# Sharing the 5x5 depthwise positional convolution between TensorE and GpSimd for images 1 to 7

A Trainium2 kernel in raw Bass, reviewed for correctness before it was run.

## The reference

~~~python
import numpy as np
import jax
import jax.numpy as jnp
def _softmax(x, axis=-1):
    return jax.nn.softmax(x, axis=axis)
def _gelu(x):
    return jax.nn.gelu(x, approximate=True)
def _silu(x):
    return jax.nn.silu(x)
def _sigmoid(x):
    return jax.nn.sigmoid(x)
def _layernorm(x, axis=-1, eps=1e-05):
    m = jnp.mean(x, axis=axis, keepdims=True)
    v = jnp.var(x, axis=axis, keepdims=True)
    return (x - m) / jnp.sqrt(v + eps)
def _scatter_add(tgt, idx, src, axis=0):
    return tgt.at[idx].add(src)
def _segment_sum(src, seg, n):
    return jax.ops.segment_sum(src, seg, n)
kernel_name = 'mk_conv_attn_hybrid_d2_conv_nchw256_r2_cb2fa0'
def setup_inputs(seed: int=0):
    np.random.seed(seed)
    _w = jnp.asarray
    def _rec_inputs():
        import jax
        import jax.numpy as jnp
        _gk = jax.random.key(seed)
        x = 7.22e-05 + 1 * jax.random.normal(jax.random.fold_in(_gk, 1), (8, 128, 32, 32), jnp.float32)
        return x
    x = _rec_inputs()
    def _L0_conv_setup():
        import jax, jax.numpy as jnp
        import numpy as np
        DIM = 128
        QK = 128
        HEADS = 8
        NWIN = 16
        TOPK = 4
        MLP_RATIO = 4
        SCALE = QK ** (-0.5)
        def _dwconv(x, w, b, pad):
            out = jax.lax.conv_general_dilated(x, w, (1, 1), [(pad, pad), (pad, pad)], feature_group_count=x.shape[1], dimension_numbers=('NCHW', 'OIHW', 'NCHW'))
            return out + b[None, :, None, None]
        def _bra(x, wq, gq, bq, wkv, gkv, bkv, w_lepe, b_lepe):
            N, C, H, W = x.shape
            j = i = NWIN
            h, w_ = (H // j, W // i)
            p2, w2 = (j * i, h * w_)
            xh = x.transpose(0, 2, 3, 1)
            xw = xh.reshape(N, j, h, i, w_, C).transpose(0, 1, 3, 2, 4, 5).reshape(N, p2, h, w_, C)
            q = xw @ wq.T * gq + bq
            kv = xw @ wkv.T * gkv + bkv
            q_pix = q.reshape(N, p2, w2, QK)
            kv_pix = kv.reshape(N, p2, w2, QK + C)
            q_win = q.mean((2, 3))
            k_win = kv[..., :QK].mean((2, 3))
            v_img = kv[..., QK:].reshape(N, j, i, h, w_, C).transpose(0, 1, 3, 2, 4, 5).reshape(N, H, W, C)
            lepe = _dwconv(v_img.transpose(0, 3, 1, 2), w_lepe, b_lepe, 2).transpose(0, 2, 3, 1)
            qd = jax.lax.stop_gradient(q_win)
            kd = jax.lax.stop_gradient(k_win)
            logit = qd * SCALE @ kd.transpose(0, 2, 1)
            _, r_idx = jax.lax.top_k(logit, TOPK)
            kv_sel = jax.vmap(lambda kvp, idx: kvp[idx])(kv_pix, r_idx)
            ch_k, ch_v = (QK // HEADS, C // HEADS)
            k_sel = kv_sel[..., :QK].reshape(N, p2, TOPK * w2, HEADS, ch_k).transpose(0, 1, 3, 2, 4)
            v_sel = kv_sel[..., QK:].reshape(N, p2, TOPK * w2, HEADS, ch_v).transpose(0, 1, 3, 2, 4)
            qh = q_pix.reshape(N, p2, w2, HEADS, ch_k).transpose(0, 1, 3, 2, 4)
            attn = jax.nn.softmax(jnp.einsum('npmqc,npmkc->npmqk', qh * SCALE, k_sel), axis=-1)
            out = jnp.einsum('npmqk,npmkc->npmqc', attn, v_sel)
            out = out.transpose(0, 1, 3, 2, 4).reshape(N, j, i, h, w_, C)
            out = out.transpose(0, 1, 3, 2, 4, 5).reshape(N, H, W, C)
            out = out + lepe
            return out.transpose(0, 3, 1, 2)
        key = jax.random.key(seed)
        ks = jax.random.split(key, 8)
        p = lambda k, shp: jax.random.normal(k, shp, jnp.float32) * 0.02
        hid = MLP_RATIO * DIM
        return {'x': jax.random.normal(ks[0], (8, DIM, 32, 32), jnp.float32), 'wq': p(ks[1], (QK, DIM)), 'gq': jnp.ones((QK,), jnp.float32), 'bq': jnp.zeros((QK,), jnp.float32), 'wkv': p(ks[2], (QK + DIM, DIM)), 'gkv': jnp.ones((QK + DIM,), jnp.float32), 'bkv': jnp.zeros((QK + DIM,), jnp.float32), 'w_lepe': p(ks[3], (DIM, 1, 5, 5)), 'b_lepe': jnp.zeros((DIM,), jnp.float32), 'w_fc1': p(ks[4], (hid, DIM)), 'g_fc1': jnp.ones((hid,), jnp.float32), 'b_fc1': jnp.zeros((hid,), jnp.float32), 'w_dw': p(ks[5], (hid, 1, 3, 3)), 'b_dw': jnp.zeros((hid,), jnp.float32), 'w_fc2': p(ks[6], (DIM, hid)), 'g_fc2': jnp.ones((DIM,), jnp.float32), 'b_fc2': jnp.zeros((DIM,), jnp.float32)}
    _L0_conv_all = _L0_conv_setup()
    _L0_conv_in = {k: v for k, v in _L0_conv_all.items() if k in ('wq', 'gq', 'bq', 'wkv', 'gkv', 'bkv', 'w_lepe', 'b_lepe', 'w_fc1', 'g_fc1', 'b_fc1', 'w_dw', 'b_dw', 'w_fc2', 'g_fc2', 'b_fc2')}
    del _L0_conv_all
    def _L1_attn_setup():
        import jax, jax.numpy as jnp
        import numpy as np
        N_HEADS = 4
        key = jax.random.key(seed)
        B, S, D = (4, 1024, 128)
        ks = jax.random.split(key, 9)
        sd = 1.0 / np.sqrt(D)
        return {'x': jax.random.normal(ks[0], (B, S, D), jnp.float32), 'Wq': jax.random.normal(ks[1], (D, D), jnp.float32) * sd, 'bq': jax.random.normal(ks[2], (D,), jnp.float32) * 0.02, 'Wk': jax.random.normal(ks[3], (D, D), jnp.float32) * sd, 'bk': jax.random.normal(ks[4], (D,), jnp.float32) * 0.02, 'Wv': jax.random.normal(ks[5], (D, D), jnp.float32) * sd, 'bv': jax.random.normal(ks[6], (D,), jnp.float32) * 0.02, 'Wo': jax.random.normal(ks[7], (D, D), jnp.float32) * sd, 'bo': jax.random.normal(ks[8], (D,), jnp.float32) * 0.02}
    _L1_attn_all = _L1_attn_setup()
    _L1_attn_in = {k: v for k, v in _L1_attn_all.items() if k in ('Wq', 'bq', 'Wk', 'bk', 'Wv', 'bv', 'Wo', 'bo')}
    del _L1_attn_all
    def _L1_ffn_setup():
        import jax, jax.numpy as jnp
        import numpy as np
        NUM_EXPERTS = 8
        TOP_K = 2
        B, S, D = (8, 4096, 128)
        def _moe(tokens, router_w, w1, b1, w2, b2):
            N = tokens.shape[0]
            E = router_w.shape[0]
            logits = tokens.astype(jnp.float32) @ router_w.astype(jnp.float32).T
            probs = jax.nn.softmax(logits, axis=-1)
            rw, re = jax.lax.top_k(probs, TOP_K)
            if TOP_K > 1:
                rw = rw / jnp.maximum(rw.sum(-1, keepdims=True), 1e-12)
            rw = rw.astype(tokens.dtype)
            combine = jnp.zeros((N, E), tokens.dtype).at[jnp.arange(N)[:, None], re].set(rw)
            out = tokens
            for e in range(E):
                h = jax.nn.gelu(tokens @ w1[e] + b1[e], approximate=False)
                y = h @ w2[e] + b2[e]
                out = out + combine[:, e:e + 1] * y
            return out
        key = jax.random.key(seed)
        ks = jax.random.split(key, 4)
        scale = 1.0 / np.sqrt(D).astype(np.float32)
        return {'input_embeddings': jax.random.normal(ks[0], (B, S, D), jnp.float32), 'router_w': jax.random.normal(ks[1], (NUM_EXPERTS, D), jnp.float32) * scale, 'w1': jax.random.normal(ks[2], (NUM_EXPERTS, D, D), jnp.float32) * scale, 'b1': jnp.zeros((NUM_EXPERTS, D), jnp.float32), 'w2': jax.random.normal(ks[3], (NUM_EXPERTS, D, D), jnp.float32) * scale, 'b2': jnp.zeros((NUM_EXPERTS, D), jnp.float32)}
    _L1_ffn_all = _L1_ffn_setup()
    _L1_ffn_in = {k: v for k, v in _L1_ffn_all.items() if k in ('router_w', 'w1', 'b1', 'w2', 'b2')}
    del _L1_ffn_all
    return {'x': x, 'L0_conv_wq': _L0_conv_in['wq'], 'L0_conv_gq': _L0_conv_in['gq'], 'L0_conv_bq': _L0_conv_in['bq'], 'L0_conv_wkv': _L0_conv_in['wkv'], 'L0_conv_gkv': _L0_conv_in['gkv'], 'L0_conv_bkv': _L0_conv_in['bkv'], 'L0_conv_w_lepe': _L0_conv_in['w_lepe'], 'L0_conv_b_lepe': _L0_conv_in['b_lepe'], 'L0_conv_w_fc1': _L0_conv_in['w_fc1'], 'L0_conv_g_fc1': _L0_conv_in['g_fc1'], 'L0_conv_b_fc1': _L0_conv_in['b_fc1'], 'L0_conv_w_dw': _L0_conv_in['w_dw'], 'L0_conv_b_dw': _L0_conv_in['b_dw'], 'L0_conv_w_fc2': _L0_conv_in['w_fc2'], 'L0_conv_g_fc2': _L0_conv_in['g_fc2'], 'L0_conv_b_fc2': _L0_conv_in['b_fc2'], 'L1_attn_Wq': _L1_attn_in['Wq'], 'L1_attn_bq': _L1_attn_in['bq'], 'L1_attn_Wk': _L1_attn_in['Wk'], 'L1_attn_bk': _L1_attn_in['bk'], 'L1_attn_Wv': _L1_attn_in['Wv'], 'L1_attn_bv': _L1_attn_in['bv'], 'L1_attn_Wo': _L1_attn_in['Wo'], 'L1_attn_bo': _L1_attn_in['bo'], 'L1_ffn_router_w': _L1_ffn_in['router_w'], 'L1_ffn_w1': _L1_ffn_in['w1'], 'L1_ffn_b1': _L1_ffn_in['b1'], 'L1_ffn_w2': _L1_ffn_in['w2'], 'L1_ffn_b2': _L1_ffn_in['b2']}
def reference(x, L0_conv_wq, L0_conv_gq, L0_conv_bq, L0_conv_wkv, L0_conv_gkv, L0_conv_bkv, L0_conv_w_lepe, L0_conv_b_lepe, L0_conv_w_fc1, L0_conv_g_fc1, L0_conv_b_fc1, L0_conv_w_dw, L0_conv_b_dw, L0_conv_w_fc2, L0_conv_g_fc2, L0_conv_b_fc2, L1_attn_Wq, L1_attn_bq, L1_attn_Wk, L1_attn_bk, L1_attn_Wv, L1_attn_bv, L1_attn_Wo, L1_attn_bo, L1_ffn_router_w, L1_ffn_w1, L1_ffn_b1, L1_ffn_w2, L1_ffn_b2):
    import jax
    import jax.numpy as jnp
    def _L0_conv_ref(x, wq, gq, bq, wkv, gkv, bkv, w_lepe, b_lepe, w_fc1, g_fc1, b_fc1, w_dw, b_dw, w_fc2, g_fc2, b_fc2):
        import jax, jax.numpy as jnp
        import numpy as np
        DIM = 128
        QK = 128
        HEADS = 8
        NWIN = 16
        TOPK = 4
        MLP_RATIO = 4
        SCALE = QK ** (-0.5)
        def _dwconv(x, w, b, pad):
            out = jax.lax.conv_general_dilated(x, w, (1, 1), [(pad, pad), (pad, pad)], feature_group_count=x.shape[1], dimension_numbers=('NCHW', 'OIHW', 'NCHW'))
            return out + b[None, :, None, None]
        def _bra(x, wq, gq, bq, wkv, gkv, bkv, w_lepe, b_lepe):
            N, C, H, W = x.shape
            j = i = NWIN
            h, w_ = (H // j, W // i)
            p2, w2 = (j * i, h * w_)
            xh = x.transpose(0, 2, 3, 1)
            xw = xh.reshape(N, j, h, i, w_, C).transpose(0, 1, 3, 2, 4, 5).reshape(N, p2, h, w_, C)
            q = xw @ wq.T * gq + bq
            kv = xw @ wkv.T * gkv + bkv
            q_pix = q.reshape(N, p2, w2, QK)
            kv_pix = kv.reshape(N, p2, w2, QK + C)
            q_win = q.mean((2, 3))
            k_win = kv[..., :QK].mean((2, 3))
            v_img = kv[..., QK:].reshape(N, j, i, h, w_, C).transpose(0, 1, 3, 2, 4, 5).reshape(N, H, W, C)
            lepe = _dwconv(v_img.transpose(0, 3, 1, 2), w_lepe, b_lepe, 2).transpose(0, 2, 3, 1)
            qd = jax.lax.stop_gradient(q_win)
            kd = jax.lax.stop_gradient(k_win)
            logit = qd * SCALE @ kd.transpose(0, 2, 1)
            _, r_idx = jax.lax.top_k(logit, TOPK)
            kv_sel = jax.vmap(lambda kvp, idx: kvp[idx])(kv_pix, r_idx)
            ch_k, ch_v = (QK // HEADS, C // HEADS)
            k_sel = kv_sel[..., :QK].reshape(N, p2, TOPK * w2, HEADS, ch_k).transpose(0, 1, 3, 2, 4)
            v_sel = kv_sel[..., QK:].reshape(N, p2, TOPK * w2, HEADS, ch_v).transpose(0, 1, 3, 2, 4)
            qh = q_pix.reshape(N, p2, w2, HEADS, ch_k).transpose(0, 1, 3, 2, 4)
            attn = jax.nn.softmax(jnp.einsum('npmqc,npmkc->npmqk', qh * SCALE, k_sel), axis=-1)
            out = jnp.einsum('npmqk,npmkc->npmqc', attn, v_sel)
            out = out.transpose(0, 1, 3, 2, 4).reshape(N, j, i, h, w_, C)
            out = out.transpose(0, 1, 3, 2, 4, 5).reshape(N, H, W, C)
            out = out + lepe
            return out.transpose(0, 3, 1, 2)
        x = x + _bra(x, wq, gq, bq, wkv, gkv, bkv, w_lepe, b_lepe)
        h1 = jnp.einsum('nchw,dc->ndhw', x, w_fc1) * g_fc1[None, :, None, None] + b_fc1[None, :, None, None]
        h1 = jax.nn.relu(_dwconv(h1, w_dw, b_dw, 1))
        h2 = jnp.einsum('nchw,dc->ndhw', h1, w_fc2) * g_fc2[None, :, None, None] + b_fc2[None, :, None, None]
        return x + h2
    def _L1_attn_ref(x, Wq, bq, Wk, bk, Wv, bv, Wo, bo):
        import jax, jax.numpy as jnp
        import numpy as np
        N_HEADS = 4
        B, S, D = x.shape
        H = N_HEADS
        W = D // H
        def heads(t):
            return t.reshape(B, S, H, W).transpose(0, 2, 1, 3)
        q = heads(x @ Wq + bq)
        k = heads(x @ Wk + bk)
        v = heads(x @ Wv + bv)
        scores = jnp.einsum('bhqw,bhkw->bhqk', q, k) / jnp.sqrt(jnp.float32(W))
        i = jnp.arange(S, dtype=jnp.float32)
        mask = (S - jnp.abs(i[:, None] - i[None, :])) / S
        scores = jax.nn.softmax(scores * mask, axis=-1)
        h = jnp.einsum('bhqk,bhkw->bhqw', scores, v)
        h = h.transpose(0, 2, 1, 3).reshape(B, S, D)
        return h @ Wo + bo
    def _L1_ffn_ref(input_embeddings, router_w, w1, b1, w2, b2):
        import jax, jax.numpy as jnp
        import numpy as np
        NUM_EXPERTS = 8
        TOP_K = 2
        B, S, D = (8, 4096, 128)
        def _moe(tokens, router_w, w1, b1, w2, b2):
            N = tokens.shape[0]
            E = router_w.shape[0]
            logits = tokens.astype(jnp.float32) @ router_w.astype(jnp.float32).T
            probs = jax.nn.softmax(logits, axis=-1)
            rw, re = jax.lax.top_k(probs, TOP_K)
            if TOP_K > 1:
                rw = rw / jnp.maximum(rw.sum(-1, keepdims=True), 1e-12)
            rw = rw.astype(tokens.dtype)
            combine = jnp.zeros((N, E), tokens.dtype).at[jnp.arange(N)[:, None], re].set(rw)
            out = tokens
            for e in range(E):
                h = jax.nn.gelu(tokens @ w1[e] + b1[e], approximate=False)
                y = h @ w2[e] + b2[e]
                out = out + combine[:, e:e + 1] * y
            return out
        b, s, d = input_embeddings.shape
        tokens = input_embeddings.reshape(b * s, d)
        return _moe(tokens, router_w, w1, b1, w2, b2).reshape(b, s, d)
    def _gn(v, G=32, eps=1e-05):
        B_, C_, H_, W_ = v.shape
        g = v.reshape(B_, G, C_ // G, H_, W_)
        m = jnp.mean(g, axis=(2, 3, 4), keepdims=True)
        s = jnp.var(g, axis=(2, 3, 4), keepdims=True)
        return ((g - m) / jnp.sqrt(s + eps)).reshape(v.shape)
    def _ln_c(v, eps=1e-06):
        m = jnp.mean(v, axis=1, keepdims=True)
        s = jnp.var(v, axis=1, keepdims=True)
        return (v - m) / jnp.sqrt(s + eps)
    def _ln_t(v, eps=1e-05):
        m = jnp.mean(v, axis=-1, keepdims=True)
        s = jnp.var(v, axis=-1, keepdims=True)
        return (v - m) / jnp.sqrt(s + eps)
    def _to_tokens(v):
        B_, C_, H_, W_ = v.shape
        return v.reshape(B_, C_, H_ * W_).transpose(0, 2, 1)
    def _from_tokens(t, like):
        B_, C_, H_, W_ = like.shape
        return t.transpose(0, 2, 1).reshape(B_, C_, H_, W_)
    x = _L0_conv_ref(x, L0_conv_wq, L0_conv_gq, L0_conv_bq, L0_conv_wkv, L0_conv_gkv, L0_conv_bkv, L0_conv_w_lepe, L0_conv_b_lepe, L0_conv_w_fc1, L0_conv_g_fc1, L0_conv_b_fc1, L0_conv_w_dw, L0_conv_b_dw, L0_conv_w_fc2, L0_conv_g_fc2, L0_conv_b_fc2)
    t = _to_tokens(x)
    t = t + _L1_attn_ref(_ln_t(t), L1_attn_Wq, L1_attn_bq, L1_attn_Wk, L1_attn_bk, L1_attn_Wv, L1_attn_bv, L1_attn_Wo, L1_attn_bo)
    t = t + _L1_ffn_ref(_ln_t(t), L1_ffn_router_w, L1_ffn_w1, L1_ffn_b1, L1_ffn_w2, L1_ffn_b2)
    x = _from_tokens(t, x)
    return x
_drawn_inputs = setup_inputs
def setup_inputs(seed=0):
    import zlib
    import numpy as np
    out = dict(_drawn_inputs(seed))
    spreads = {'L0_conv_gq': (1.0, 0.2),
     'L0_conv_bq': (0.0, 0.1),
     'L0_conv_gkv': (1.0, 0.2),
     'L0_conv_bkv': (0.0, 0.1),
     'L0_conv_b_lepe': (0.0, 0.1),
     'L0_conv_g_fc1': (1.0, 0.6),
     'L0_conv_b_fc1': (0.0, 0.739),
     'L0_conv_b_dw': (0.0, 0.1),
     'L0_conv_g_fc2': (1.0, 0.6),
     'L0_conv_b_fc2': (0.0, 0.1),
     'L1_ffn_b1': (0.0, 0.323),
     'L1_ffn_b2': (0.0, 0.1)}
    factors = {'L0_conv_w_fc1': 5.1, 'L0_conv_w_dw': 4.712, 'L1_attn_bq': 24.251, 'L1_attn_bk': 172.119}
    for name, (base, spread) in spreads.items():
        noise = np.random.default_rng([zlib.crc32(name.encode()), seed]).standard_normal(out[name].shape)
        drawn = base * np.exp(spread * noise) if base else spread * noise
        out[name] = jnp.asarray(drawn.astype(out[name].dtype))
    for name, factor in factors.items():
        out[name] = (out[name] * factor).astype(out[name].dtype)
    return out
~~~

## The kernel before

This version passed the check below.

Parts that the change does not touch are left out, as marked.

~~~python
from contextlib import ExitStack
import concourse.bass as bass
from concourse import mybir
F32 = mybir.dt.float32
F32R = mybir.dt.float32r
U32 = mybir.dt.uint32
ALU = mybir.AluOpType
ACT = mybir.ActivationFunctionType
AX = mybir.AxisListType
IMAGES, C, SIDE = 8, 128, 32
TOK = SIDE * SIDE
HALF = TOK // 2
WIN_SIDE = SIDE // 2
WINS = WIN_SIDE * WIN_SIDE
WTILES = WINS // 128
PX = 4
SLOTS = 4
KEYS = SLOTS * PX
HEADS_A, CH_A = 8, 16
SCALE_A = float(C) ** -0.5
LSIDE = SIDE + 4
TAPS5 = 25
GROUPS = 4
MSIDE = SIDE + 2
QUADS = GROUPS * 4
PAIRS = GROUPS // 2
TAPS3 = 9
DIAGONALS = QUADS * 3
WEIGHT_DMAS = 2 + 4 * (3 + 1) + 4 * (1 + PAIRS)
HEADS_C, CH_C = 4, 32
TT = TOK // 128
UNITS = TT * HEADS_C
AHEAD = 3
P_BUFFERS = AHEAD
PROJECTED = 21
TURNED_BUFFERS = 2 * HEADS_C
LN_EPS = 1e-5
TABLES = 6
EXPERTS = 8
BAND = 2 * TOK - 128
SECTIONS = [("wqkv", 384), ("qkv_bias", 384), ("fc1", 512), ("fc2", 512), ("attn_q", 384), ("attn_k", 384),
# ... lines 42 to 47 left out
COLUMN = {}
# ... lines 49 to 52 left out
PACKED = _at
# ... lines 54 to 82 left out
ROUTED = ["windows", "logits"] + [("qkv", t, p) for t in range(WTILES) for p in range(PX)] + [("v", 0), ("v", 1)]
LEPE = [("lepe", b) for b in range(2)]
RING_A = ImageRing([(name, 0) for name in ROUTED],
# ... lines 86 to 102 left out
NEXT_IMAGE = 4
def main_order():
    order = [("dw", 0, 0), ("dw", 0, 1), ("fc1", 2), ("fc1", 3), ("dw", 1, 0), ("dw", 1, 1)]
    order += ["fc2", ("centred", 0, 0), ("centred", 0, 1), ("var", 0, 0), ("var", 0, 1),
              ("rstd", 0, 0), ("rstd", 0, 1), "v"]
    for h in range(HEADS_C):
        order.append(("q", h))
# ... lines 110 to 114 left out
    for u in range(UNITS):
        if u > 0:
            order.append(("turned", u))
        if u + AHEAD < UNITS:
            order.append(("scores", u + AHEAD))
        order += {PROJECTED: [("wo", 0)], PROJECTED + 3: [("centred", 1, 0)]}.get(u, [])
    order += [("var", 1, 0), ("wo", 1), ("centred", 1, 1), ("rstd", 1, 0), ("var", 1, 1), ("rstd", 1, 1),
              "router", ("hidden", 0), "start", "combine", ("hidden", 1)]
    for e in range(EXPERTS):
        order.append(("expert", e))
        if e + 2 < EXPERTS:
            order.append(("hidden", e + 2))
        if e in (NEXT_IMAGE, NEXT_IMAGE + 1):
            order.append(("fc1", e - NEXT_IMAGE))
    return order
ORDER_B = main_order()
RING_B = EarlyRing(ORDER_B, [("fc1", 0), ("fc1", 1)], 3)
PROJECTIONS_AFTER = {"router": [(0, 0)], "combine": [(0, 1), (0, 2)], ("hidden", 1): [(0, 3), (1, 0)],
                     "start completed": [(1, 1), (1, 2)], ("expert", 0): [(1, 3)]}
LEPE_PASSES = 2
LEPE_GROUPS = [(a, tap) for a in range(LEPE_PASSES) for tap in range(TAPS5 + 1)]
LEPE_BEFORE = {("dw", 0, 0): 12, ("dw", 1, 0): 8, "fc2": 10, ("centred", 0, 0): 6, ("var", 0, 0): 5, ("rstd", 0, 0): 6, "v": 5}
LEPE_DMAS = 16
VALUE_STEPS = 5 * PX
LINKS_A1 = 20
LINKS_A2 = 14
EARLY_STEPS = 8
LATE_STEPS = 2
LINKS_B = 67 - 4 - TT
def hybrid_layers(nc, x, x_by_window, packed, gains, out, table):
    with ExitStack() as ctx:
        def sb(name, shape, dt=F32):
            return ctx.enter_context(nc.sbuf_tensor(name, shape, dt))
        def sem(name):
            return ctx.enter_context(nc.semaphore(name))
        W = sb("W", [128, PACKED])
        def w(name, a=0, b=None):
            at, width = COLUMN[name]
            return W[:, at + a:at + (width if b is None else b)]
        def col(name, i=0):
            return w(name, i, i + 1)
        X = sb("X", [128, TOK])
        Q = sb("Q", [128, WTILES, PX, C])
        KV = sb("KV", [128, WTILES, PX, 2 * C])
        V_PAD = sb("V_PAD", [128, LSIDE, LSIDE])
        KVSEL = sb("KVSEL", [128, WTILES, KEYS, 2 * C])
        PROD = sb("PROD", [128, KEYS * C])
        S = [sb("S", [128, PX, KEYS, HEADS_A])[:],
             KVSEL[:, 0, :, 0:PX * HEADS_A].rearrange("p k (q h) -> p q k h", q=PX)]
        SUMS = sb("SUMS", [128, WTILES, 2, PX * HEADS_A])
        TOP = sb("TOP", [128, WTILES, 8])
        CHOSEN = sb("CHOSEN", [128, WTILES, 8], U32)
        XLEPE = sb("XLEPE", [128, TOK])
        X_SUM4, QWIN, KWIN = (PROD[:, i * WINS:(i + 1) * WINS] for i in range(3))
        PRODUCTS = [KV[:, i].rearrange("p x c -> p (x c)") for i in range(2)]
        IMAGE_0_PROD = KV[:].rearrange("p t x c -> p (t x c)")
        TAPS = PROD[:, 512:512 + GROUPS * TAPS3].rearrange("p (g dx dy) -> p g dx dy", g=GROUPS, dx=3)
        DW_STAGE = PROD[:, 576:576 + QUADS].rearrange("p (q g) -> p q g", q=4)
        FC1_STAGE = PROD[:, 1024:1024 + 128 * GROUPS].rearrange("p (g q c) -> p g q c", g=GROUPS, q=4)
        XR = sb("XR", [128, TOK])
        DIAG = sb("DIAG", [128, GROUPS * TAPS3, 32])
        early_taps = COLUMN["fc2"][1] // 32
        LEPE_DIAG = [w("fc2").rearrange("p (k c) -> p k c", c=32),
                     sb("LEPE_DIAG", [128, TAPS5 - early_taps, 32])[:]]
        FC2 = sb("FC2", [128, PAIRS * 4, C])
        FC1_COLS = sb("FC1_COLS", [128, 2 * GROUPS])
        DW_COLS = sb("DW_COLS", [128, 4, PAIRS])
        STACKED = sb("STACKED", [128, 2 * HEADS_C * TOK])
        QS = STACKED[:, 0:HEADS_C * TOK].rearrange("p (h n) -> p h n", h=HEADS_C)
        KS = STACKED[:, HEADS_C * TOK:2 * HEADS_C * TOK].rearrange("p (h n) -> p h n", h=HEADS_C)
        H1_PAD = sb("H1_PAD", [128, 2, MSIDE, MSIDE])
        STD = sb("STD", [128, 2, TT // 2])
        PT = sb("PT", [128, TURNED_BUFFERS, TT, 128])
        H2 = PT[:, 0:GROUPS].rearrange("p g t q -> p (g t q)").rearrange("p (a q n) -> p a q n", a=PAIRS, q=4)
        TN = sb("TN", [128, TOK])
        SQ = sb("SQ", [128, TOK])
        ATT = SQ
        V = sb("V", [128, TT, C])
        P = sb("P", [128, P_BUFFERS, TOK])
        HG = P
        LEPE_OUT = P[:, 2]
        UNUSED = sb("UNUSED", [128, 1])
        NEGMAX = sb("NEGMAX", [128, P_BUFFERS, 2])
        L = sb("L", [128, TT, HEADS_C])
        RT = TN[:, HALF + 2 * C:HALF + 3 * C]
        ACC = PT[:, GROUPS]
        spare = PT[:, GROUPS + 1].rearrange("p t q -> p (t q)")
        PROBS, BEST, BEST_AT, COMB, PICK = (
            spare[:, i * TT * EXPERTS:(i + k) * TT * EXPERTS] for i, k in ((0, 1), (1, 1), (2, 1), (3, 1), (4, 2)))
        PROBS, BEST, BEST_AT, COMB = (v.rearrange("p (t e) -> p t e", t=TT) for v in (PROBS, BEST, BEST_AT, COMB))
        BEST_AT = BEST_AT.bitcast(U32)
        PICK = PICK.rearrange("p (k t e) -> p k t e", k=2, t=TT)
        RSTAT = spare[:, 6 * TT * EXPERTS:6 * TT * EXPERTS + 4 * TT].rearrange("p (i t) -> p i t", i=4)
        BEST_ATF, BEST_W = (spare[:, at:at + 2 * TT].rearrange("p (t k) -> p t k", t=TT)
                            for at in (7 * TT * EXPERTS, 8 * TT * EXPERTS))
        COMB_T = PT[0:EXPERTS, GROUPS - 1].rearrange("p t q -> p (t q)")
        psA = [ctx.enter_context(nc.psum_tensor(f"psA{i}", [128, HALF], F32)) for i in range(2)]
        psB = [ctx.enter_context(nc.psum_tensor(f"psB{i}", [128, 2 * HALF], F32)) for i in range(3)]
        weights_in = sem("weights_in")
        unpermuted = sem("unpermuted")
        ready = sem("ready")
        x_in, raster_in, out_done = sem("x_in"), sem("raster_in"), sem("out_done")
        a_ready = [sem(f"a_ready{i}") for i in range(2)]
        a_free = [sem(f"a_free{i}") for i in range(2)]
        b_ready = [sem(f"b_ready{i}") for i in range(3)]
        b_free = [sem(f"b_free{i}") for i in range(3)]
        xsum_ready, kv_ready, table_in = sem("xsum_ready"), sem("kv_ready"), sem("table_in")
        v_ready, diag_ready, win_ready, chosen_ready = sem("v_ready"), sem("diag_ready"), sem("win_ready"), sem("chosen_ready")
        kvsel_in = [sem(f"kvsel_in{t}") for t in range(WTILES)]
        products_ready, products_summed = sem("products_ready"), sem("products_summed")
        s_ready, e_ready, attended_ready = sem("s_ready"), sem("e_ready"), sem("attended_ready")
        pv_done, value_step, sums_ready = sem("pv_done"), sem("value_step"), sem("sums_ready")
        lepe_half_done, lepe_copied, lepe_in, x1_ready = sem("lepe_half_done"), sem("lepe_copied"), sem("lepe_in"), sem("x1_ready")
        h1_ready, h2_ready, x2_ready = sem("h1_ready"), sem("h2_ready"), sem("x2_ready")
        centred_ready, square_ready, std_ready, rstd_ready, norm_ready = (
            sem("centred_ready"), sem("square_ready"), sem("std_ready"), sem("rstd_ready"), sem("norm_ready"))
        table_loaded = sem("table_loaded")
        high_ready, qk_ready, vt_ready = sem("high_ready"), sem("qk_ready"), sem("vt_ready")
        scaled_ready, p_ready = sem("scaled_ready"), sem("p_ready")
        rx_ready, att_ready = sem("rx_ready"), sem("att_ready")
        sum_ready, rsub_ready, rexp_ready = sem("sum_ready"), sem("rsub_ready"), sem("rexp_ready")
        comb_ready, combt_ready = sem("comb_ready"), sem("combt_ready")
        acc_ready, hg_ready, out_ready = sem("acc_ready"), sem("hg_ready"), sem("out_ready")
        fences = {e: sem(f"fence_{e}") for e in ("DVE", "Pool", "SP", "PE")}
        dve_a1, dve_a2, dve_b = sem("dve_a1"), sem("dve_a2"), sem("dve_b")
        dve_a2_image_0 = sem("dve_a2_image_0")
        table_rows = table.rearrange("(t p) f -> p t f", p=128)
        ident = w("ident")
        def pooled_before(m, t):
            return 0 if isinstance(m, int) and m == 0 else WTILES * m - 1 + t
        def products_before(m, t):
            return 2 * PX * pooled_before(m, t)
        def fence(engine):
            engine.sem_inc(fences[engine.engine.name], 1)
        block = ctx.enter_context(nc.Block())
        @block.sync
        def _(sp):
            def load_x(m):
                sp.dma_start(X[:], x_by_window[bass.ds(m, 1)].rearrange("a c n -> (a c) n")).then_inc(x_in, 16)
            def load_raster(m):
                if not (isinstance(m, int) and m == 0):
                    sp.wait_ge(x1_ready, m)
                sp.dma_start(XLEPE[:], x[bass.ds(m, 1)].rearrange("a c n -> (a c) n")).then_inc(raster_in, 16)
            def x_is_free(m):
                for h in range(2):
                    sp.wait_ge(a_ready[RING_A.slot(("v", h))], RING_A.turn(("v", h), m - 1))
                sp.wait_ge(xsum_ready, m)
            def store_table(m):
                sp.wait_ge(kv_ready, m + 1)
                fence(sp)
                for t in range(WTILES):
                    if not (isinstance(m, int) and m == 0):
                        sp.wait_ge(kvsel_in[t], 16 * SLOTS * m)
                sp.dma_start(table_rows, KV[:].rearrange("p t x c -> p t (x c)")).then_inc(table_in, 16)
            def store_out(n):
                sp.wait_ge(out_ready, n + 1)
                sp.dma_start(out[bass.ds(n, 1)].rearrange("a (t p) c -> p (a t) c", p=128), ACC).then_inc(out_done, 16)
            def spread_lepe(m):
                sp.wait_ge(lepe_copied, 2 * (m + 1))
                for a in range(LEPE_PASSES):
                    for b in range(2):
                        r, at = 2 * a + b, HALF * b + 256 * a
                        for c in range(4):
                            sp.dma_start(XLEPE[32 * r:32 * r + 32, 256 * c:256 * c + 256],
                                         LEPE_OUT[32 * c:32 * c + 32, at:at + 256]).then_inc(lepe_in, 16)
            def image_traffic(n, second, first, after):
                if second is not None:
# ... lines 282 to 292 left out
            for q in range(4):
                rows = slice(32 * q, 32 * q + 32)
                for dx in range(3):
                    sp.dma_start(TAPS[rows, :, dx], gains[32 * dx:32 * dx + 32, 512:512 + DIAGONALS].rearrange(
                        "c (g q dy) -> q c g dy", g=GROUPS, q=4)[q]).then_inc(weights_in, 16)
                at = COLUMN["g_fc1"][0]
                sp.dma_start(FC1_COLS[rows], packed[:, at:at + 2 * GROUPS].rearrange("(c q) k -> q c k", q=4)[q]
# ... lines 300 to 327 left out
        def _(pe):
# ... lines 329 to 337 left out
            def a_project(m, t, p):
# ... lines 339 to 341 left out
                at = p * WINS + t * 128
                pe.matmul(ps[:, 0:384], X[:, at:at + 128], w("wqkv"), **whole).then_inc(done, 1)
            def a_values(m, h):
                ps, done = open_a(("v", h), m)
                pe.matmul(ps[:], w("wqkv", 256, 384), X[:, h * HALF:(h + 1) * HALF], **whole).then_inc(done, 1)
            def a_windows(m):
                pe.wait_ge(xsum_ready, m + 1)
                ps, done = open_a("windows", m)
                pe.matmul(ps[:, 0:WINS], w("wqkv", 0, 128), X_SUM4, **whole)
                pe.matmul(ps[:, WINS:2 * WINS], w("wqkv", 128, 256), X_SUM4, **whole).then_inc(done, 1)
            def a_logits(m):
                pe.wait_ge(win_ready, 2 * (m + 1))
                ps, done = open_a("logits", m)
                for t in range(WTILES):
                    mm = pe.matmul(ps[:, t * WINS:(t + 1) * WINS], QWIN[:, t * 128:(t + 1) * 128], KWIN, **whole)
                mm.then_inc(done, 1)
            def a_attended(m, t):
                image_0 = isinstance(m, int) and m == 0
                pe.wait_ge(attended_ready, WTILES if image_0 else WTILES * m + t + 1)
                ps, done = open_a(("attended", t), m)
                for p in range(PX):
                    mm = pe.transpose(ps[:, p * 128:(p + 1) * 128], Q[:, t, p, :], ident)
                mm.then_inc(done, 1)
            def lepe_taps(m, groups):
                for a, tap in groups:
                    if (a, tap) == LEPE_GROUPS[0]:
                        pe.wait_ge(diag_ready, 8)
                        pe.wait_ge(v_ready, PX * (m + 1))
                        for b in range(2):
                            pe.wait_ge(a_free[b], RING_A.turn(("lepe", b), m))
# ... lines 372 to 524 left out
                                  start=t == 0, stop=t == TT - 1)
                if part == HEADS_C - 1:
                    pe.wait_ge(rx_ready, TT * n + c + 1)
                    for h in range(HEADS_C):
                        mm = pe.matmul(psA[s][CH_C * h:CH_C * (h + 1), 128:256], L[:, c, h:h + 1].broadcast_to([128, CH_C]),
                                       ident, **whole)
                    mm.then_inc(a_ready[s], 1)
            def behind(u, n):
                c, part = divmod(u, HEADS_C)
                if c > 0:
                    times_values(c - 1, part, n)
            def stages_b_to_d(n, second, first):
                groups = list(LEPE_GROUPS)
                for name in ORDER_B:
                    if second is not None:
                        count = LEPE_BEFORE.get(name, 0)
                        lepe_taps(second, groups[:count])
                        groups = groups[count:]
                    if name not in RING_B.early:
                        emit(name, n)
                    elif second is not None:
                        emit(name, second)
                    if name[0] == "scores" and name[1] >= AHEAD:
                        behind(name[1] - AHEAD, n)
                    if name[0] == "turned" and name[1] + AHEAD >= UNITS:
                        behind(name[1], n)
                    if name == ("turned", UNITS - 1):
                        for part in range(HEADS_C):
                            times_values(TT - 1, part, n)
                    if second is not None and name in (("var", 1, 0), ("wo", 1)):
                        a_attended(second, int(name[0] == "wo"))
                    if first is not None:
                        for t, p in PROJECTIONS_AFTER.get(name, []):
                            a_project(first, t, p)
                        if name == ("centred", 1, 1):
                            a_windows(first)
                        if name == ("var", 1, 1):
                            a_logits(first)
                        if name == ("hidden", 3):
# ... lines 564 to 572 left out
            a_first_half(0)
            lepe_taps(0, LEPE_GROUPS)
            for t in range(WTILES):
                a_attended(0, t)
            for name in RING_B.early:
                emit(name, 0)
            a_first_half(1)
            with pe.Fori(0, IMAGES - 2) as n:
                stages_b_to_d(n, n + 1, n + 2)
            stages_b_to_d(IMAGES - 2, IMAGES - 1, None)
            stages_b_to_d(IMAGES - 1, None, None)
        @block.scalar
        def _(act):
            def a_values(m):
                for hy in range(2):
                    s = RING_A.slot(("v", hy))
                    act.wait_ge(a_ready[s], RING_A.turn(("v", hy), m))
                    for wx in range(2):
                        act.activation(V_PAD[:, 2 + hy:2 + hy + SIDE:2, 2 + wx:2 + wx + SIDE:2],
                                       psA[s][:, wx * WINS:(wx + 1) * WINS].rearrange("c (j i) -> c j i", i=WIN_SIDE),
                                       ACT.Identity, bias=col("bv_a")).then_inc(v_ready, 1)
                    act.wait_ge(v_ready, PX * m + 2 * hy + 2)
                    act.sem_inc(a_free[s], 1)
            def a_windows(m):
                s = RING_A.slot("windows")
                act.wait_ge(a_ready[s], RING_A.turn("windows", m))
                for i, (out, bias) in enumerate(((QWIN, "bq_a"), (KWIN, "bk_a"))):
                    act.activation(out, psA[s][:, i * WINS:(i + 1) * WINS], ACT.Identity, bias=col(bias),
                                   scale=1.0 / PX).then_inc(win_ready, 1)
                act.wait_ge(win_ready, 2 * (m + 1))
                act.sem_inc(a_free[s], 1)
            def lepe_copy(m):
                if not (isinstance(m, int) and m == 0):
                    act.wait_ge(lepe_in, 16 * LEPE_DMAS * m)
                for b in range(2):
                    act.wait_ge(a_ready[b], RING_A.turn(("lepe", b), m))
# ... lines 609 to 622 left out
            def fc1(g, n):
                if g >= 2:
                    done = ("dw", 0, 1)
                    act.wait_ge(b_ready[RING_B.slot(done)], RING_B.turn(done, n))
                evacuate(("fc1", g), n, h1_ready, lambda ps: act.activation(
                    H1_PAD[:, g % 2, 1:1 + SIDE, 1:1 + SIDE], ps[:].rearrange("c (y x) -> c y x", y=SIDE),
                    ACT.Identity, bias=FC1_COLS[:, GROUPS + g:GROUPS + g + 1], scale=FC1_COLS[:, g:g + 1]))
            def dw(pair, x, n):
                evacuate(("dw", pair, x), n, h2_ready, *(lambda ps, h=h: act.activation(
                    H2[:, pair, 2 * x + h, :], ps[:, h * HALF:(h + 1) * HALF], ACT.Relu,
                    bias=DW_COLS[:, 2 * x + h, pair:pair + 1]) for h in range(2)))
            def centred(i, half, n):
                s = RING_B.slot(("centred", i, half))
                turn = RING_B.turn(("centred", i, half), n)
# ... lines 637 to 662 left out
            def stages_b_to_d(n, second, first):
# ... lines 664 to 680 left out
                for h in range(HEADS_C):
                    if h == 3:
                        exp(0, n)
                    for kind, stacked in (("q", QS), ("k", KS)):
# ... lines 685 to 688 left out
                        act.activation(stacked[0:96, h].bitcast(F32R), psB[s][0:96, :], ACT.Identity,
                                       bias=col(f"b{kind}_c", h)[0:96]).then_inc(high_ready, 1)
                exp(1, n)
                for u in range(1, UNITS):
# ... lines 693 to 738 left out
        def _(dve):
            class Chain:
                def __init__(self, counter, per_image):
                    self.counter, self.per_image = counter, per_image
                def at_image(self, n, done=0):
                    self.base, self.k = n * self.per_image, done
                def mark(self, ins):
                    self.k += 1
# ... lines 747 to 757 left out
            def second_chain(m):
                return image_0_chain if isinstance(m, int) and m == 0 else later_chain
            def first_half(m):
                chain = first_chain
                def sums():
                    chain.at_image(m)
                    dve.wait_ge(x_in, 16 * (m + 1))
                    if not (isinstance(m, int) and m == 0):
                        dve.wait_ge(attended_ready, WTILES * m)
                    dve.tensor_reduce(X_SUM4, X[:].rearrange("c (p w) -> c w p", p=PX), AX.X,
                                      ALU.add).then_inc(xsum_ready, 1)
                def rows(t, p):
                    if t == 0 and p == 0 and not (isinstance(m, int) and m == 0):
                        dve.wait_ge(table_in, 16 * m)
                    s = RING_A.slot(("qkv", t, p))
                    dve.wait_ge(a_ready[s], RING_A.turn(("qkv", t, p), m))
                    bias = w("qkv_bias")
                    chain.mark(dve.tensor_tensor(Q[:, t, p, :], psA[s][:, 0:128], bias[:, 0:128], ALU.add))
                    chain.mark(dve.tensor_tensor(KV[:, t, p, :], psA[s][:, 128:384], bias[:, 128:384], ALU.add))
                    chain.settle()
                    dve.sem_inc(a_free[s], 1)
                    if t == WTILES - 1 and p == PX - 1:
                        dve.sem_inc(kv_ready, 1)
                        chain.check()
                def choose():
                    s = RING_A.slot("logits")
                    dve.wait_ge(a_ready[s], RING_A.turn("logits", m))
                    fence(dve)
                    for t in range(WTILES):
                        chain.mark(dve.max(TOP[:, t, :], psA[s][:, t * WINS:(t + 1) * WINS]))
                    chain.settle()
                    fence(dve)
                    for t in range(WTILES):
                        chain.mark(dve.max_index(CHOSEN[:, t, :], TOP[:, t, :], psA[s][:, t * WINS:(t + 1) * WINS]))
# ... lines 792 to 795 left out
            def second_half(m):
                chain = second_chain(m)
                alone = isinstance(m, int) and m == 0
                def multiply_keys(t, q):
                    if q == 0:
# ... lines 801 to 808 left out
                def sum_products(t, i):
# ... lines 810 to 812 left out
                    dve.tensor_reduce(S[t][:, q, keys, :], PRODUCTS[i % 2].rearrange("p (k h c) -> p k h c", h=HEADS_A, c=CH_A),
                                      AX.X, ALU.add).then_inc(products_summed, 1)
                def less_maximum(t):
                    top, by_head = SUMS[:, t, 0, :], S[t].rearrange("p q k h -> p q h k")
# ... lines 817 to 830 left out
                def multiply_values(t, q):
                    chain.settle()
                    chain.mark(dve.tensor_tensor(IMAGE_0_PROD.rearrange("p (k h c) -> p k h c", k=KEYS, h=HEADS_A),
                                                 KVSEL[:, t, :, C:2 * C].rearrange("p k (h c) -> p k h c", h=HEADS_A),
                                                 S[t][:, q].unsqueeze(3).broadcast_to([128, KEYS, HEADS_A, CH_A]),
                                                 ALU.mult))
                def attend(t, q):
                    chain.settle()
                    chain.mark(dve.tensor_reduce(Q[:, t, q, :], IMAGE_0_PROD.rearrange("p (k f) -> p f k", k=KEYS),
                                                 AX.X, ALU.add))
                    if q == PX - 1:
                        chain.settle()
                        dve.sem_inc(pv_done, 1)
                        heads = Q[:, t].rearrange("p q (h c) -> p (q h) c", h=HEADS_A)
                        dve.tensor_tensor(heads, heads, SUMS[:, t, 1, :].unsqueeze(2)
                                          .broadcast_to([128, PX * HEADS_A, CH_A]), ALU.mult).then_inc(attended_ready, 1)
                def key_steps(t):
                    if not (alone and t == 1):
                        return [lambda t=t, i=i: sum_products(t, i) for i in range(2 * PX)]
                    return [step for q in range(PX)
                            for step in (lambda t=t, q=q: multiply_keys(t, q), lambda t=t, q=q: sum_channels(t, q))]
                def value_steps(t):
                    return [step for q in range(PX)
                            for step in (lambda t=t, q=q: multiply_values(t, q), lambda t=t, q=q: attend(t, q))]
                second_keys = key_steps(1)
                steps = key_steps(0) + [lambda: less_maximum(0)] + second_keys[:4] + [lambda: sum_keys(0)]
                steps += second_keys[4:] + [lambda: less_maximum(1), lambda: sum_keys(1)]
                return steps + (value_steps(1) if alone else [])
            def window_residual(m, t):
                if t == 0:
                    dve.wait_ge(lepe_in, 16 * LEPE_DMAS * (m + 1))
                dims = dict(j=WIN_SIDE, hy=2, i=WIN_SIDE, wx=2)
                s = RING_A.slot(("attended", t))
                dve.wait_ge(a_ready[s], RING_A.turn(("attended", t), m))
                for p in range(PX):
                    hy, wx = divmod(p, 2)
                    place = XLEPE[:].rearrange("c (j hy i wx) -> c hy j i wx", **dims)[:, hy, 8 * t:8 * t + 8, :, wx]
                    second_chain(m).mark(dve.scalar_tensor_tensor(
                        out=place, in0=psA[s][:, p * 128:(p + 1) * 128].rearrange("c (j i) -> c j i", j=8),
                        scalar=col("b_lepe"), in1=place, op0=ALU.add, op1=ALU.add))
                second_chain(m).settle()
                dve.sem_inc(a_free[s], 1)
            def to_stream(m):
                if not (isinstance(m, int) and m == 0):
                    s = RING_B.slot("start")
                    dve.wait_ge(b_ready[s], RING_B.turn("start", m - 1))
                dve.tensor_copy(XR[:], XLEPE[:]).then_inc(x1_ready, 1)
                second_chain(m).check()
            def stages_b_to_d(n, second, first):
# ... lines 880 to 911 left out
                def scale_scores(u):
                    ps, free = arrived(("scores", u))
                    b = u % P_BUFFERS
                    if u == 2 and second is not None:
                        dve.wait_ge(lepe_in, 16 * LEPE_DMAS * (second + 1))
                    at = TOK - 128 - 128 * (u // HEADS_C)
                    fence(dve)
                    dve.tensor_tensor_reduce(P[:, b, :], ps[:], w("band", at, at + TOK), 1.0, -3.0e38,
                                             ALU.mult, ALU.max, NEGMAX[:, b, 0:1]).then_inc(free, 1)
                    negate_maximum(u)
                def negate_maximum(u):
                    s, b = RING_B.slot(("scores", u)), u % P_BUFFERS
                    dve.wait_ge(b_free[s], RING_B.turn(("scores", u), n) + 1)
                    dve.tensor_scalar(NEGMAX[:, b, 1:2], NEGMAX[:, b, 0:1], -1.0, None,
                                      ALU.mult).then_inc(scaled_ready, 1)
                def normaliser(c):
                    dve.wait_ge(p_ready, UNITS * n + HEADS_C * (c + 1))
# ... lines 929 to 986 left out
                spread(1, 1)
                dve.tensor_tensor(XR[:, columns(0)], XR[:, columns(0)], TN[:, columns(0)], ALU.add).then_inc(sum_ready, 1)
                normalise(1, 1)
                dve.tensor_tensor(XR[:, columns(1)], XR[:, columns(1)], TN[:, columns(1)], ALU.add).then_inc(sum_ready, 1)
                ps, free = arrived("router")
                logits = ps[:, 0:TT * EXPERTS].rearrange("p (t e) -> p t e", t=TT)
# ... lines 993 to 1069 left out
        def _(pool):
            def gathers(m, t):
                if t == 0:
                    pool.wait_ge(chosen_ready, m + 1)
                    pool.wait_ge(table_in, 16 * (m + 1))
                    if not (isinstance(m, int) and m == 0):
                        pool.wait_ge(pv_done, 1)
                    fence(pool)
                for s in range(SLOTS):
                    pool.indirect_dma_start(
                        KVSEL[:, t, PX * s:PX * (s + 1), :].rearrange("p x c -> p (x c)"), None, table,
                        bass.IndirectOffsetOnAxis(ap=CHOSEN[:, t, s:s + 1], axis=0)).then_inc(kvsel_in[t], 16)
            def key_product(m, t, i):
                if i == 0:
                    pool.wait_ge(kvsel_in[t], 16 * SLOTS * (m + 1))
                if t == 1 or i > 1:
                    pool.wait_ge(products_summed, products_before(m, t) + i - 1)
                q, half = divmod(i, 2)
                keys = slice(half * KEYS // 2, (half + 1) * KEYS // 2)
                pool.tensor_tensor(PRODUCTS[i % 2].rearrange("p (k c) -> p k c", c=C), KVSEL[:, t, keys, 0:C],
                                   Q[:, t, q, :].unsqueeze(1).broadcast_to([128, KEYS // 2, C]), ALU.mult
                                   ).then_inc(products_ready, 1)
            def values(m, t):
                done = VALUE_STEPS * pooled_before(m, t)
                pool.wait_ge(e_ready, WTILES * m + t + 1)
                for q in range(PX):
                    fence(pool)
                    pool.tensor_tensor(PROD[:].rearrange("p (k h c) -> p k h c", k=KEYS, h=HEADS_A),
                                       KVSEL[:, t, :, C:2 * C].rearrange("p k (h c) -> p k h c", h=HEADS_A),
                                       S[t][:, q].unsqueeze(3).broadcast_to([128, KEYS, HEADS_A, CH_A]),
                                       ALU.mult).then_inc(value_step, 1)
                    done = done + 1
                    pool.wait_ge(value_step, done)
                    for keys in (8, 4, 2, 1):
                        into = PROD[:, 0:keys * C] if keys > 1 else Q[:, t, q, :]
                        pool.tensor_tensor(into, PROD[:, 0:keys * C], PROD[:, keys * C:2 * keys * C], ALU.add
                                           ).then_inc(value_step, 1)
                        done = done + 1
                        pool.wait_ge(value_step, done)
                pool.wait_ge(sums_ready, WTILES * m + t + 1)
                heads = Q[:, t].rearrange("p q (h c) -> p (q h) c", h=HEADS_A)
                pool.tensor_tensor(heads, heads, SUMS[:, t, 1, :].unsqueeze(2).broadcast_to([128, PX * HEADS_A, CH_A]),
                                   ALU.mult).then_inc(attended_ready, 1)
            pool.memset(V_PAD[:], 0.0).then_inc(ready, 1)
            pool.memset(H1_PAD[:], 0.0).then_inc(ready, 1)
            for s in range(2):
                pool.sem_inc(a_free[s], 1)
            for s in range(3):
                pool.sem_inc(b_free[s], 1)
            pool.sem_inc(out_done, 16)
            pool.sem_inc(table_loaded, 1)
            pool.wait_ge(weights_in, 16 * WEIGHT_DMAS)
            pool.wait_ge(ready, 3)
            for q in range(4):
                rows = slice(32 * q, 32 * q + 32)
                for late, taps in enumerate((slice(0, early_taps), slice(early_taps, TAPS5))):
                    shape = [32, taps.stop - taps.start, 32]
                    pool.tensor_tensor(LEPE_DIAG[late][rows], ident[rows, rows].unsqueeze(1).broadcast_to(shape),
                                       w("lepe_w")[rows, taps].unsqueeze(2).broadcast_to(shape), ALU.mult
                                       ).then_inc(diag_ready, 1)
                    pool.wait_ge(diag_ready, 2 * q + late + 1)
            def window_stage(m):
                for t in range(WTILES):
                    gathers(m, t)
                for t in range(WTILES):
                    for i in range(2 * PX):
                        key_product(m, t, i)
                for t in range(WTILES):
                    values(m, t)
            for t in range(WTILES):
                gathers(0, t)
            for i in range(2 * PX):
                key_product(0, 0, i)
            values(0, 0)
            window_stage(1)
            with pool.Fori(0, IMAGES - 2) as n:
                window_stage(n + 2)
def kernel(**inputs):
    import numpy as np
    import concourse.bacc as bacc
    from concourse.bass_utils import run_bass_kernel_spmd
    a = {k: np.asarray(v) for k, v in inputs.items()}
# ... lines 1152 to 1161 left out
    def by_quarter(m):
        return m.transpose(0, 2, 1, 3).reshape(GROUPS, 128, -1)
    dw = np.zeros((128, DIAGONALS), f32)
    dw[:96] = L0["w_dw"].reshape(GROUPS, 32, 4, 3, 3).transpose(4, 1, 0, 2, 3).reshape(96, -1)
    eye = np.zeros((128, 32), f32)
    eye[:96] = np.tile(np.eye(32, dtype=f32), (3, 1))
# ... lines 1168 to 1171 left out
    parts = {
# ... lines 1173 to 1195 left out
        "iota": np.broadcast_to(np.tile(np.arange(EXPERTS, dtype=f32), TT), (128, TT * EXPERTS)),
# ... lines 1197 to 1210 left out
    args = [nc.dram_tensor(k, v.shape, F32, kind="ExternalInput").ap() for k, v in arrays.items()]
    out = nc.dram_tensor("out_dram", (IMAGES, TOK, C), F32, kind="ExternalOutput").ap()
    table = nc.dram_tensor("window_table", (WINS, PX * 2 * C), F32).ap()
# ... lines 1214 to 1218 left out
~~~

## The change

The 5x5 depthwise convolution on V ran wholly on TensorE as 26 small matmul groups per pass. For every image after the first, the last ten taps now go to the Pool engine. Pool multiplies a shifted window of `V_PAD` by that tap's per-channel weight and adds the product into `XLEPE`, after TensorE's partial sum has been spread there. This shortens TensorE's stream, uses Pool time left after the window attention, and needs no new SBUF because the product lives in the idle `KV[:, 0]`.

~~~diff
--- before.py
+++ after.py
@@ -132,9 +132,11 @@
 PROJECTIONS_AFTER = {"router": [(0, 0)], "combine": [(0, 1), (0, 2)], ("hidden", 1): [(0, 3), (1, 0)],
                      "start completed": [(1, 1), (1, 2)], ("expert", 0): [(1, 3)]}
 LEPE_PASSES = 2
 LEPE_GROUPS = [(a, tap) for a in range(LEPE_PASSES) for tap in range(TAPS5 + 1)]
-LEPE_BEFORE = {("dw", 0, 0): 12, ("dw", 1, 0): 8, "fc2": 10, ("centred", 0, 0): 6, ("var", 0, 0): 5, ("rstd", 0, 0): 6, "v": 5}
+POOL_TAPS = 10
+SHARED_GROUPS = [(a, tap) for a, tap in LEPE_GROUPS if not TAPS5 - POOL_TAPS <= tap < TAPS5]
+LEPE_BEFORE = {("dw", 0, 0): 6, ("dw", 1, 0): 6, "fc2": 6, ("centred", 0, 0): 5, ("var", 0, 0): 3, ("rstd", 0, 0): 3, "v": 3}
 LEPE_DMAS = 16
 VALUE_STEPS = 5 * PX
 LINKS_A1 = 20
 LINKS_A2 = 14
@@ -166,8 +168,9 @@
         CHOSEN = sb("CHOSEN", [128, WTILES, 8], U32)
         XLEPE = sb("XLEPE", [128, TOK])
         X_SUM4, QWIN, KWIN = (PROD[:, i * WINS:(i + 1) * WINS] for i in range(3))
         PRODUCTS = [KV[:, i].rearrange("p x c -> p (x c)") for i in range(2)]
+        TAP = KV[:, 0].rearrange("p x c -> p (x c)")
         IMAGE_0_PROD = KV[:].rearrange("p t x c -> p (t x c)")
         TAPS = PROD[:, 512:512 + GROUPS * TAPS3].rearrange("p (g dx dy) -> p g dx dy", g=GROUPS, dx=3)
         DW_STAGE = PROD[:, 576:576 + QUADS].rearrange("p (q g) -> p q g", q=4)
         FC1_STAGE = PROD[:, 1024:1024 + 128 * GROUPS].rearrange("p (g q c) -> p g q c", g=GROUPS, q=4)
@@ -223,8 +226,9 @@
         kvsel_in = [sem(f"kvsel_in{t}") for t in range(WTILES)]
         products_ready, products_summed = sem("products_ready"), sem("products_summed")
         s_ready, e_ready, attended_ready = sem("s_ready"), sem("e_ready"), sem("attended_ready")
         pv_done, value_step, sums_ready = sem("pv_done"), sem("value_step"), sem("sums_ready")
+        tap_ready, lepe_done = sem("tap_ready"), sem("lepe_done")
         lepe_half_done, lepe_copied, lepe_in, x1_ready = sem("lepe_half_done"), sem("lepe_copied"), sem("lepe_in"), sem("x1_ready")
         h1_ready, h2_ready, x2_ready = sem("h1_ready"), sem("h2_ready"), sem("x2_ready")
         centred_ready, square_ready, std_ready, rstd_ready, norm_ready = (
             sem("centred_ready"), sem("square_ready"), sem("std_ready"), sem("rstd_ready"), sem("norm_ready"))
@@ -533,9 +537,9 @@
                 c, part = divmod(u, HEADS_C)
                 if c > 0:
                     times_values(c - 1, part, n)
             def stages_b_to_d(n, second, first):
-                groups = list(LEPE_GROUPS)
+                groups = list(SHARED_GROUPS)
                 for name in ORDER_B:
                     if second is not None:
                         count = LEPE_BEFORE.get(name, 0)
                         lepe_taps(second, groups[:count])
@@ -583,8 +587,10 @@
             stages_b_to_d(IMAGES - 1, None, None)
         @block.scalar
         def _(act):
             def a_values(m):
+                if not isinstance(m, int):
+                    act.wait_ge(lepe_done, POOL_TAPS * (m - 1))
                 for hy in range(2):
                     s = RING_A.slot(("v", hy))
                     act.wait_ge(a_ready[s], RING_A.turn(("v", hy), m))
                     for wx in range(2):
@@ -768,8 +774,10 @@
                                       ALU.add).then_inc(xsum_ready, 1)
                 def rows(t, p):
                     if t == 0 and p == 0 and not (isinstance(m, int) and m == 0):
                         dve.wait_ge(table_in, 16 * m)
+                        if not isinstance(m, int):
+                            dve.wait_ge(lepe_done, POOL_TAPS * (m - 1))
                     s = RING_A.slot(("qkv", t, p))
                     dve.wait_ge(a_ready[s], RING_A.turn(("qkv", t, p), m))
                     bias = w("qkv_bias")
                     chain.mark(dve.tensor_tensor(Q[:, t, p, :], psA[s][:, 0:128], bias[:, 0:128], ALU.add))
@@ -858,8 +866,10 @@
                 return steps + (value_steps(1) if alone else [])
             def window_residual(m, t):
                 if t == 0:
                     dve.wait_ge(lepe_in, 16 * LEPE_DMAS * (m + 1))
+                    if not (isinstance(m, int) and m == 0):
+                        dve.wait_ge(lepe_done, POOL_TAPS * m)
                 dims = dict(j=WIN_SIDE, hy=2, i=WIN_SIDE, wx=2)
                 s = RING_A.slot(("attended", t))
                 dve.wait_ge(a_ready[s], RING_A.turn(("attended", t), m))
                 for p in range(PX):
@@ -1088,8 +1098,23 @@
                 keys = slice(half * KEYS // 2, (half + 1) * KEYS // 2)
                 pool.tensor_tensor(PRODUCTS[i % 2].rearrange("p (k c) -> p k c", c=C), KVSEL[:, t, keys, 0:C],
                                    Q[:, t, q, :].unsqueeze(1).broadcast_to([128, KEYS // 2, C]), ALU.mult
                                    ).then_inc(products_ready, 1)
+            def last_taps(m):
+                pool.wait_ge(lepe_in, 16 * LEPE_DMAS * (m + 1))
+                pool.wait_ge(v_ready, PX * (m + 1))
+                acc = XLEPE[:].rearrange("c (y x) -> c y x", y=SIDE)
+                product = TAP.rearrange("c (y x) -> c y x", y=SIDE)
+                for k in range(POOL_TAPS):
+                    tap = TAPS5 - POOL_TAPS + k
+                    dy, dx = divmod(tap, 5)
+                    done = POOL_TAPS * (m - 1) + k + 1
+                    fence(pool)
+                    pool.tensor_scalar(product, V_PAD[:, dy:dy + SIDE, dx:dx + SIDE], col("lepe_w", tap), 0.0,
+                                       ALU.mult, ALU.add).then_inc(tap_ready, 1)
+                    pool.wait_ge(tap_ready, done)
+                    pool.tensor_tensor(acc, acc, product, ALU.add).then_inc(lepe_done, 1)
+                    pool.wait_ge(lepe_done, done)
             def values(m, t):
                 done = VALUE_STEPS * pooled_before(m, t)
                 pool.wait_ge(e_ready, WTILES * m + t + 1)
                 for q in range(PX):
@@ -1135,8 +1160,9 @@
                     for i in range(2 * PX):
                         key_product(m, t, i)
                 for t in range(WTILES):
                     values(m, t)
+                last_taps(m)
             for t in range(WTILES):
                 gathers(0, t)
             for i in range(2 * PX):
                 key_product(0, 0, i)
~~~

## The check

The check is the build for the chip, then a run in the instruction-level simulator with its race detector on. The run must end, and the outputs must be finite and agree with the reference within bounds. The ways it can end:

A. it passes
B. a data race: two accesses to the same memory (SBUF, PSUM or DRAM) that nothing orders, a PSUM bank conflict among them
C. a semaphore race: a wait that different increments can meet, or an increment or clear that is not ordered with a wait and can change what the wait sees
D. deadlock or hang: instructions wait on each other for ever, whether the build finds the cycle, the simulator stops, or the run times out
E. NaN or inf turns up in an output or on the way
F. wrong values: finite, but they differ from the reference by more than the check allows
G. a read of memory that was never written or still holds another tile's data, or an access out of bounds
H. the build refuses the kernel: no space, an operand or instruction that the hardware rules do not allow, or a check of the builder such as low-precision accumulation
I. the chip stops the program with an error

## The review, before the run

**Split of the taps.** `SHARED_GROUPS` keeps taps 0 to 14 and group 25 in each pass, which is 16 × 2 = 32 groups. The new `LEPE_BEFORE` sums to 6+6+6+5+3+3+3 = 32, so none is dropped. The first group (0, 0) and last group (1, 25) survive, so start, stop and increment conditions tied to them should hold. Group (0, 25), apparently the raster add, was index 25 and is now index 15. Both fall in the batch before `"fc2"`, so that wait keeps its place among the emits. Image 0 still runs all `LEPE_GROUPS`, and `last_taps` is never called for it.

**XLEPE.**
- Pool starts after `pool.wait_ge(lepe_in, 16 * LEPE_DMAS * (m + 1))`, which is the full count of the 16 spread DMAs.
- Each in-place add is followed by `pool.wait_ge(lepe_done, done)`.
- `window_residual` waits for `POOL_TAPS * m`. The last `done` for image m is 10(m−1)+10 = 10m, so the counts match: 10 for image 1 and 70 for image 7.
- The next `load_raster` waits on `x1_ready`, which follows that wait on DVE.

**TAP, which is KV[:, 0] and PRODUCTS[0].**
- Earlier readers are `sum_products`. `values(m, 1)` waits for `e_ready`, which must follow `less_maximum(1)` and so all eight sums of that tile.
- `store_table(m)` finished reading before the gathers, by `table_in`.
- The next writer is `rows` of image m+1, which waits for `POOL_TAPS * (m - 1)` with its own m. For m = 2 that is 10, the end of `last_taps(1)`. Integer m is only 0 or 1, with no earlier Pool taps.
- Within the loop, `tap_ready` orders write before read, and `lepe_done` orders read before the next write.

**V_PAD.** Pool waits for `v_ready` at `PX * (m + 1)`, the complete count of four activations per image. The next `a_values` waits for `lepe_done`. Pool had waited on `tap_ready` before each add, so that wait also covers the `V_PAD` reads.

**Semaphores.** `tap_ready` and `lepe_done` are incremented by Pool alone, one at a time, each followed by a wait. The next image's increments need `v_ready` from ScalarE and the rows from DVE, both after their own `lepe_done` waits. Two extra semaphores should fit in the 256 the Trainium skill's overview lists. Ten more fences per image on `fence_Pool` stay small.

**Deadlock.** This deserves the least trust. `window_residual(m, 0)` used to need only `values(m, 0)`. It now needs `last_taps(m)`, hence `values(m, 1)`, hence DVE's `less_maximum(1)` and `sum_keys(1)`. If those steps stood after `window_residual(m, 0)` in DVE's stream, the engines would lock.

The step list ends with `sum_keys(1)`. TensorE issues `a_attended(second, 1)` right after `("wo", 1)` and blocks there until `values(second, 1)` is done. The DVE steps should therefore be finished before the residual, although their exact place is in omitted lines. The waits in `rows` and `a_values` come later than the residual and add no cycle. `lepe_in` depends on work early in the same iteration, and `v_ready` on work before it.

**Shapes and layout.** `TAP` is 4 × 256 = 1024 wide, viewed as 32 × 32. `V_PAD[:, dy:dy + SIDE, dx:dx + SIDE]` reaches at most index 35 of 36. Channels are on partitions in `V_PAD`, `XLEPE` and `lepe_w`, and `LEPE_DIAG` already uses that row order. `divmod(tap, 5)` assumes row-major taps, the natural layout, though the TensorE body is hidden.

**Hardware rules and numerics.** All Pool operands are in SBUF and fp32, so the Trainium skill's PSUM rule that GpSimd cannot touch PSUM is respected. The tensor-scalar form takes one [128, 1] pointer and one immediate. Moving ten fp32 additions changes only rounding order. `V_PAD`'s border was zeroed by memset, and no new buffer is read unwritten.

Chances: A 0.82, B 0.04, C 0.02, D 0.06, E 0.005, F 0.025, G 0.005, H 0.02, I 0.005.

Forecast: A

## The result

The version passed the check. It also gave the right result on a Trainium2 chip.

## Which parts matter

Each of these was run through the same check:

- the change without its part at lines 587 to 772 (from `for hy in range(2):`) of the kernel before: passed the check
- the change without its part at lines 1092 to 1139 (from `def values(m, t):`) of the kernel before: deadlocked ("DeadlockException: Deadlock detected! / simulate(): machine quiescent with 15 timeline(s) still parked — deadlock: /   core 0 I-2444: parked on DeviceAcquire { device: Engine { engine: PE, component: WAIT_STAGE }, role: OTHER, parts: DeviceParts { mask: 65535, mode: 0 } }")

## Why

The version passed the check and gave the right result on a chip. What follows says why, and where the printed lines stop.

**Taps.** `SHARED_GROUPS` drops taps 15 to 24 from both passes, leaving 32 of 52 groups. The new `LEPE_BEFORE` counts sum to 32. Pool's loop covers the same ten taps through `tap = TAPS5 - POOL_TAPS + k`. Image 0 keeps `lepe_taps(0, LEPE_GROUPS)`, and `last_taps` runs only from `window_stage`, so for m = 1 to 7. A count sum of 31 would leave out the last group, (1, 25). Not run.

**XLEPE.** TensorE's partial sum reaches `XLEPE` through the 16 spread DMAs. Pool begins after `pool.wait_ge(lepe_in, 16 * LEPE_DMAS * (m + 1))`, their full total. DVE changes the same tile in `window_residual`, after `dve.wait_ge(lepe_done, POOL_TAPS * m)`. Pool's last value for image m is 10(m−1) + 10 = 10m, so the wait opens only after the tenth add. Without that wait, nothing printed orders Pool's adds against DVE's update. Not run.

**The run without Pool's part.** `last_taps(m)` is called on Pool after both `values(m, t)` calls. The residual's wait stands on DVE before its first read of `psA`. With Pool's part removed, no instruction increments `lepe_done`. For image 1 DVE waits for 10, and the count stays 0. The deadlock in that run agrees with this. The tool text counts 15 parked timelines and names one, parked on acquiring TensorE's wait stage, but it names no semaphore. A likely chain is that DVE never frees the `psA` slots and TensorE stops behind it, which the text does not prove.

**TAP and V_PAD.** `TAP` is `KV[:, 0]`, which DVE's `rows` writes for the next image. ScalarE's `a_values` rewrites `V_PAD`. Both received a wait on `POOL_TAPS * (m - 1)`, and the run without these two waits also passed. So they are not what keeps this version free of races in the check.

The number suggests why for `rows`. For image m+1 its wait is for 10m, the value DVE also awaits in `window_residual(m, 0)`. The residual therefore covers `rows` if it comes earlier on DVE. For `a_values` the likely chain runs from the residual through `dve.sem_inc(a_free[s], 1)` to TensorE's later `psA` groups and `a_ready`. TensorE emits `a_attended(second, ...)` before the projections of `first`, which fits. The full order of `RING_A` and DVE's stage order are not printed, so both chains are inference.

**TAP after the key products.** `last_taps(m)` follows `values(m, 1)`, which waits on `e_ready` for tile 1. By then DVE has summed that tile's products out of `KV`, as long as `e_ready` follows `less_maximum(1)`. Placing `last_taps` between the two `values` calls would lose that wait on `e_ready`; the order for `PRODUCTS[0]` would then rest on other edges, such as the wait on `lepe_in`. Not run.

**Within one tap.** `tap_ready` orders the product's write before the add's read. `lepe_done` orders that read before the next tap's write. Each is raised by Pool alone and awaited at its exact value.

**Not settled.** No run removes the residual's wait alone, or the two passing waits one at a time. No time is shown, so whether the change gained speed is open.

## On a chip

Little is left open on correctness, because this version was also run on a Trainium2 chip and gave the right result. The GPSIMD Engine Reference page of the Trainium skill warns that consecutive Pool instructions do not order the eight cores against each other; by the code, each tap keeps its data on its own partitions and waits on its own semaphores. Whether sharing SBUF ports with VectorE costs time on the chip is shown by nothing here.

## The review in hindsight

The forecast was right. The deciding step was the count match at `window_residual`: "The last `done` for image m is 10(m−1)+10 = 10m, so the counts match", with Pool as the only engine that raises `lepe_done`. The deadlock in the run without Pool's part agrees with this.

One argument was right but, in the check, not needed. The review rested the reuse of `KV[:, 0]` and `V_PAD` on the new waits in `rows` and `a_values`: "The next `a_values` waits for `lepe_done`." The run without both passed, so other edges already order those accesses in the check. Comparing the numbers would have suggested it for `rows`: its wait for image m+1 and the residual's wait for image m are both 10m on DVE.

The deadlock argument was also weaker than it read. TensorE blocking at `a_attended(second, 1)` does not by itself place DVE's tile 1 steps before `window_residual(m, 0)`, which waits for `a_attended(second, 0)` but not for `a_attended(second, 1)`. The review did say that the exact place was in omitted lines and kept 0.06 on D. The pass closes that doubt.

## What to carry to other kernels

When part of an accumulation moves to another engine, check that the tap or group counts still sum to the whole, and that the consumer waits for the exact final count of the new producer. When a change adds several waits on one semaphore, compare their values along each engine: here the check still passed with the two waits in `rows` and `a_values` left out together, though the edges that replace them are inferred and no chip run of that version is shown. Taking out the producer while its waiters remain deadlocked the kernel, so the two belong in one change.
